# A change to a kernel

A Trainium2 kernel in raw Bass. Each change is traced through the code before it is run; then its result is given, and at the end why.

## The inputs

From the reference program:

~~~python
kernel_name = 'mk_metaformer_d1_conv_nchw256_r4_a75307'
~~~

The reference program's inputs, by name, type and shape:

~~~text
x: float32 [32, 64, 56, 56]
L0_conv_weight: float32 [64, 64, 3, 3]
L0_conv_gamma: float32 [64]
L0_conv_beta: float32 [64]
L0_ffn_Wr: float32 [64, 8]
L0_ffn_br: float32 [8]
L0_ffn_W1: float32 [8, 64, 64]
L0_ffn_b1: float32 [8, 64]
L0_ffn_g1: float32 [8, 64]
L0_ffn_be1: float32 [8, 64]
L0_ffn_m1: float32 [8, 64]
L0_ffn_v1: float32 [8, 64]
L0_ffn_W2: float32 [8, 64, 64]
L0_ffn_b2: float32 [8, 64]
L0_ffn_g2: float32 [8, 64]
L0_ffn_be2: float32 [8, 64]
L0_ffn_m2: float32 [8, 64]
L0_ffn_v2: float32 [8, 64]
L0_ffn_Wo: float32 [8, 64, 64]
L0_ffn_bo: float32 [8, 64]
~~~

## The kernel

This version passes the check below. Parts that the changes do not touch are left out, as marked.

~~~python
from contextlib import ExitStack
import concourse.bass as bass
from concourse import mybir
F32 = mybir.dt.float32
F32R = mybir.dt.float32r
F16 = mybir.dt.float16
BF16 = mybir.dt.bfloat16
I32 = mybir.dt.int32
ALU = mybir.AluOpType
ACT = mybir.ActivationFunctionType
AX = mybir.AxisListType
P = 128
B, C, H, W = 32, 64, 56, 56
# ... lines 14 to 24 stand in the diff
NG = BG * W
QUADS = E // 4
UNITS = G * QUADS
POINTS = 6
LN_EPS, BN1_EPS, BNF_EPS = 1e-5, 1e-5, 1e-3
EXP_MASK = 0x7F800000
SQRT2 = 2.0 ** 0.5
class Schedule:
    def __init__(self, t, x1, centre, power, var, root, square, inv, logits, gate, turn, wb):
# ... lines 34 to 59 stand in the diff
        wr = sb("wr", [P, E], F32)
        brb = sb("brb", [W, 2, E], F32)
        bias = sb("bias", [P, 2, PAIRS], F32)
        negb2 = sb("negb2", [P, PAIRS], F32)
        expert_const = sb("expert_const", [C, P], F32)
        gate_w = sb("gate_w", [C, C], F32)
        wT = sb("wT", [C, W], F32)
        bn = sb("bn", [P, 17], F32)
        SCALE, OFFSET, SW, OFFSET1 = bn[:, 0:1], bn[:, 1:2], bn[:, 2:3], bn[:, 16:17]
        gb = sb("gb", [P, 2], F32)
        fold = ExitStack()
        rows = sb("rows", [P, 4, E * C], F32, fold)
        cols = sb("cols", [P, 6, 2, PAIRS], F32, fold)
        wraw = sb("wraw", [P, E, C], F32, fold)
        w2raw = sb("w2raw", [P, PAIRS, C], F32, fold)
        c2sel = sb("c2sel", [P, PAIRS, 2, 2 * E], F32, fold)
        tmp = sb("tmp", [P, 2, E * C], F32, fold)
        fold.close()
# ... lines 78 to 91 stand in the diff
        o = sb("o", [P, B, W], F32)
        t = sb("t", [P, G, NG], F32)
        xc = sb("xc", [P, 2, STEPS, 2, NG], F32)
        spread = sb("spread", [P, STEPS, 2, NG], F32)
        rs = sb("rs", [P, NG], F32)
        sq = sb("sq", [P, NG], F32)
        vareps = sb("vareps", [P, NG], F32)
        upper = sb("upper", [P, NG], F32)
        placed = sb("placed", [C, PAIRS * 2, W], F32)
# ... lines 101 to 108 left out
        ps = ctx.enter_context(nc.psum_tensor("ps", [P, 8, 512], F32))
        L1_BANKS, L2_BANKS, ACC_BANKS = 0, (2, 4), 6
        s_cw = sem("s_cw")
        s_ffn = sem("s_ffn")
        s_w2 = sem("s_w2")
        s_const = sem("s_const")
        s_zero = sem("s_zero")
        s_dve = sem("s_dve")
        f_pool = sem("f_pool")
        f_act = sem("f_act")
        f_dve = sem("f_dve")
# ... lines 120 to 132 stand in the diff
        t_done = sem("t_done")
        x1_done = sem("x1_done")
        centre_done = sem("centre_done")
        xc_kept = sem("xc_kept")
        xc_done = sem("xc_done")
        var_done = sem("var_done")
        var_read = sem("var_read")
        root_steps = sem("root_steps")
        root_done = sem("root_done")
# ... lines 142 to 147 left out
        logits_done = sem("logits_done")
# ... lines 149 to 164 left out
        z2_full = [sem(f"z2_full{i}") for i in range(2)]
        v_done = [sem(f"v_done{i}") for i in range(2)]
        centre_free = sem("centre_free")
        logits_free = sem("logits_free")
        turn_free = sem("turn_free")
        wb_free = sem("wb_free")
        l1_free = sem("l1_free")
        l2_free = sem("l2_free")
        l3_free = sem("l3_free")
        l3_done = sem("l3_done")
        upper_done = sem("upper_done")
# ... lines 176 to 184 stand in the diff
        STEADY = Schedule(
            t=(12, 15, 18, 21), x1=(20, 24, 26, 32), centre=(31, 43), power=(33, 45),
            var=52, root=54, square=57, inv=(60, 62), logits=87, gate=90, turn=93, wb=95)
        AHEAD = Schedule(
            t=(0, 0, 0, 0), x1=(0, 0, 0, 0), centre=(1, 2), power=(1, 2),
            var=3, root=3, square=3, inv=(3, 3), logits=5, gate=5, turn=5, wb=5)
        def places_at(when, h):
            return [g for g in range(len(when)) if when[g] == h]
        def body_of_chunks(chunk):
            for k in range(RP):
                chunk(k, k % 2, k == 0, min(RP - 1 - k, 2))
        def prep_point(prep, k, s, left, half):
            if left:
                prep(STEADY, k + 1, 1 - s, half + HALVES)
            if left > 1:
                prep(STEADY, k + 2, s, half)
        def prep_ahead(prep):
            for h in range(AHEAD.logits):
                prep(AHEAD, 0, 0, h)
# ... lines 204 to 216 stand in the diff
                for s in stored:
                    sp.sem_inc(s, 16)
# ... lines 219 to 241 stand in the diff
                            sp.wait_ge(x_loaded[p], 32)
                        load_half(q, q, p)
                def spread_rs(q, s):
                    sp.wait_ge(rs_done, q + 1)
                    for i in range(2 * STEPS):
                        sp.dma_start(rs_rows[s, :, i // 2, i % 2], rs[32 * i:32 * i + 2, :]).then_inc(rs_kept, 16)
                    sp.wait_ge(rs_kept, 32 * STEPS * q + 32 * STEPS)
                    for p in range(STEPS):
                        for h in range(2):
                            sp.dma_start(spread[64 * h:64 * h + 64, p],
# ... lines 252 to 261 stand in the diff
                        sp.wait_ge(x1g_done, G * k + 2)
                        load_half(k + 2, s, 0)
                    if not first:
                        store(k - 1, G - 1)
                    if left > 1:
                        sp.wait_ge(x1g_done, G * k + G)
                        load_half(k + 2, s, 1)
                    if left:
                        spread_rs(k + 1, 1 - s)
                    for g in range(G - 1):
                        store(k, g)
                    if not left:
# ... lines 274 to 276 left out
                for s in stored:
                    sp.wait_ge(s, 32 * RP + 16)
            @block.gpsimd
            def _(pool):
                for s, n in (*((u, 1) for u in u_done), (feat_done, 1)):
                    pool.sem_inc(s, n)
                nc.gpsimd.memset(ident[:], 0.0).then_inc(s_const, 1)
                nc.gpsimd.memset(halves[:], 0.0).then_inc(s_const, 1)
                nc.gpsimd.memset(ones64[:], 0.0)
                nc.gpsimd.memset(var_ones[:], 0.0)
                pool.wait_ge(s_const, 2)
                nc.gpsimd.affine_select(out=ident[:], in_=ident[:], compare_op=ALU.not_equal, fill=1.0, base=0,
                                        pattern=[[-1, P]], channel_multiplier=1).then_inc(s_const, 1)
                for n, base in enumerate((0, C, -C)):
                    pool.wait_ge(s_const, 3 + n)
                    nc.gpsimd.affine_select(out=halves[:], in_=halves[:], compare_op=ALU.not_equal, fill=0.5, base=base,
                                            pattern=[[-1, P]], channel_multiplier=1).then_inc(s_const, 1)
                for h in range(2):
                    pool.wait_ge(s_const, 6 + h)
                    nc.gpsimd.memset(ones64[64 * h:64 * h + 64, 64 * h:64 * h + 64], 1.0 / C).then_inc(s_const, 1)
                for h in range(2):
# ... lines 298 to 303 stand in the diff
                    dma(cols[:, i, 0, :], vec.rearrange("(q two) h -> (two h) q", two=2), allow_slow_non_contiguous=True).then_inc(s_ffn, 16)
                for i, vec in enumerate((g2, v2, b2, m2, be2)):
                    for hi in range(2):
                        dma(cols[64 * hi:64 * hi + 64, i, 1, :], vec.rearrange("(t n) h -> t h n", t=2)[hi], allow_slow_non_contiguous=True).then_inc(s_ffn, 16)
                for hi in range(2):
                    dma(wraw[64 * hi:64 * hi + 64], W1.rearrange("e d h -> d e h")).then_inc(s_ffn, 16)
                    dma(wo[64 * hi:64 * hi + 64], Wo.rearrange("(t n) h c -> t h n c", t=2)[hi]).then_inc(s_ffn, 16)
                dma(gb[0:64, 1:2], beta.rearrange("(c o) -> c o", o=1)).then_inc(s_ffn, 16)
                dma(gb[64:128, 1:2], beta.rearrange("(c o) -> c o", o=1)).then_inc(s_ffn, 16)
                for hi in range(2):
                    dma(brb[:, hi, :], br.rearrange("(o e) -> o e", o=1).broadcast_to([W, E])).then_inc(s_ffn, 16)
                dma(w2raw[:], W2.rearrange("(q two) h k -> (two h) q k", two=2)).then_inc(s_w2, 16)
                pool.wait_ge(s_zero, 2)
                for hi in range(2):
                    dma(wr[64 * hi:64 * hi + 64, :], Wr).then_inc(s_ffn, 16)
                    dma(expert_const[E * hi:E * hi + E, 64 * hi:64 * hi + 64], bo).then_inc(s_w2, 16)
# ... lines 320 to 325 left out
                def inverse_root(var, first):
                    step(T.tensor_tensor(var, var, first, ALU.mult))
                    step(T.tensor_tensor(var, var, first, ALU.mult))
                    step(T.tensor_scalar(var, var, -0.5, 1.5, ALU.mult, ALU.add))
                    step(T.tensor_tensor(first, first, var, ALU.mult))
# ... lines 331 to 339 left out
                step(T.tensor_tensor(col(2), col(2), col(3), ALU.subtract))
                step(T.tensor_scalar(wr[:], wr[:], 1.0 / B, None, ALU.mult))
# ... lines 342 to 350 left out
                for n in range(PAIRS):
                    for hi in range(2):
                        half = slice(64 * hi, 64 * hi + 64)
                        e = PAIRS * hi + n
                        step(T.tensor_copy(c2sel[half, n].rearrange("p a e -> p (a e)")[:, e:e + 3 * E + 1:3 * E],
                                           bias[half, 1, n:n + 1].broadcast_to([C, 2])))
# ... lines 357 to 359 left out
                for hi in range(2):
                    half = slice(64 * hi, 64 * hi + 64)
                    step(T.tensor_tensor(w2[half], w2raw[half],
                                         row(2)[half].rearrange("p (q two k) -> p q two k", two=2, k=C)[:, :, hi, :], ALU.mult))
# ... lines 364 to 367 left out
                def feature(q, s):
                    for p in range(STEPS):
                        pool.wait_ge(u_done[p], q + 2)
                    pool.wait_ge(logits_done, q + 1)
                    nc.gpsimd.tensor_tensor(feat2[:], xc[:, s, 0], xc[:, s, 1], ALU.add).then_inc(p_feat, 1)
                    for n, half in enumerate((NG // 2, NG // 4)):
                        pool.wait_ge(p_feat, FEAT_STEPS * q + n + 1)
                        nc.gpsimd.tensor_tensor(feat2[:, :, 0:half], feat2[:, :, 0:half], feat2[:, :, half:2 * half], ALU.add).then_inc(p_feat, 1)
                    pool.wait_ge(p_feat, FEAT_STEPS * q + FEAT_STEPS)
                    nc.gpsimd.tensor_tensor(feat[:], feat2[:, :, 0:W], feat2[:, :, W:2 * W], ALU.add).then_inc(feat_done, 1)
                def add_const(k, s, g):
# ... lines 379 to 381 left out
                    images = slice(BG * g, BG * g + BG)
                    nc.gpsimd.tensor_tensor(o[:, images, :], xin[:, s, images, :], gconst[:, s:s + 1, :].broadcast_to([P, BG, W]),
                                            ALU.add).then_inc(x1g_done, 1)
                def add_upper(k, g):
                    pool.wait_ge(upper_done, G * k + g + 2)
# ... lines 387 to 389 left out
                def chunk(k, s, first, left):
                    for g in range(G - 1):
                        add_const(k, s, g)
                    if not first:
# ... lines 394 to 396 left out
                    if left:
                        for p in range(STEPS):
                            norm(k + 1, 1 - s, p)
                        feature(k + 1, 1 - s)
                    add_upper(k, 1)
                    add_upper(k, 2)
                    if not left:
                        add_upper(k, G - 1)
                for p in range(STEPS):
                    norm(0, 0, p)
                feature(0, 0)
# ... lines 408 to 449 stand in the diff
                    pe.wait_ge(u_done[g // 2], k + 2)
                    if i:
                        pe.wait_ge(h_done[0], unit + 1)
                    elif not (isinstance(k, int) and k == 0 and u == 0):
                        pe.wait_ge(h_done[1], unit)
                    pe.sem_inc(l1_free, 1)
                    for two in range(2):
                        for ab in range(2):
                            half = slice(64 * ab, 64 * ab + 64)
                            last = mm(ps[64 * two:64 * two + 64, L1_BANKS + ab, 0:NG], w1[half, P * q + C * two:P * q + C * two + C],
                                      xc[half, s, g // 2, ab ^ (g % 2), :], start=True, stop=True)
                    last.then_inc(z1_full[i], 1)
                def layer2(k, u, ab, first, left):
# ... lines 463 to 469 left out
                    if ab == 0 and u == 1 and left:
                        pe.wait_ge(var_read, k + 2)
                    if ab == 0 and u == UNITS - 1 and left:
                        pe.wait_ge(logits_read, k + 2)
                    if ab == 1 and left > 1 and u in (5, 7):
                        pe.wait_ge(xc_kept, STEPS * k + 2 * STEPS + (1 if u == 5 else 2))
                    pe.sem_inc(l2_free, 1)
                    for low, i in ((0, 0), (1, 1), (0, 1), (1, 0)):
                        rows_ = slice(64 * low, 64 * low + 64)
                        last = mm(ps[64 * i:64 * i + 64, L2_BANKS[ab] + low, 0:NG], w2[rows_, Q + QUADS * i, :],
                                  h[rows_, u % 2, i, ab, :], start=True, stop=True)
                    last.then_inc(z2_full[ab], 1)
                def layer3(k, u, d):
                    unit, g, Q = UNITS * k + u, u // QUADS, u % QUADS
                    if d == 0:
                        for ab in range(2):
                            pe.wait_ge(v_done[ab], unit + 2)
                        if Q == 0:
                            pe.wait_ge(out_done, G * k + g + 1)
                            pe.wait_ge(upper_done, G * k + g + 1)
                        pe.sem_inc(l3_free, 1)
                    for low, par in ((0, 0), (1, 1), (0, 1), (1, 0)):
                        rows_ = slice(64 * low, 64 * low + 64)
                        last = mm(ps[64 * par:64 * par + 64, ACC_BANKS + low, 0:NG], wo[rows_, 2 * Q + d, :],
                                  v[rows_, u % 2, par ^ (g % 2), d, :], start=(Q == 0 and d == 0), stop=(Q == QUADS - 1 and d == 1))
                    if d:
                        last.then_inc(l3_done, 1)
                def prep(at, q, s, h):
                    Y, Z = L2_BANKS
                    for p in places_at(at.centre, h):
                        pe.wait_ge(x1_done, G * q + 2 * p + 2 + G)
                        if at is AHEAD or isinstance(q, int) and q == 1:
# ... lines 502 to 505 left out
                        pe.sem_inc(centre_free, 1)
                        for low, high in ((0, 0), (1, 1), (0, 1), (1, 0)):
                            rows_ = slice(64 * low, 64 * low + 64)
                            g = 2 * p + (low ^ high)
                            last = mm(ps[64 * high:64 * high + 64, Z + low, 0:NG], centre64[rows_, :],
                                      xin[rows_, s, BG * g:BG * g + BG, :], start=True, stop=True)
                        last.then_inc(centre_done, 1)
                    if h == at.var:
                        pe.wait_ge(xc_done, STEPS * q + STEPS)
                        if at is STEADY:
                            pe.wait_ge(v_done[0], UNITS * (q - 1) + 2)
                        for i in range(2 * STEPS):
                            last = mm(ps[32 * i:32 * i + 32, Y, 0:NG], var_ones[:], spread[:, i // 2, i % 2, :], start=True, stop=True)
                        last.then_inc(var_done, 1)
                    if h == at.logits:
                        pe.wait_ge(feat_done, q + 2)
                        if at is STEADY:
# ... lines 523 to 525 left out
                        pe.sem_inc(logits_free, 1)
                        for par in range(2):
                            for low in range(2):
                                rows_ = slice(64 * low, 64 * low + 64)
                                last = mm(ps[0:W, Y + low, E * par:E * par + E], feat[rows_, par, :], wr[rows_, :], start=True, stop=True)
                        last.then_inc(logits_done, 1)
                    if h == at.turn:
                        pe.wait_ge(gate_done, q + 1)
                        if at is STEADY:
                            pe.wait_ge(v_done[0], UNITS * (q - 1) + UNITS - 1 + 2)
                        pe.sem_inc(turn_free, 1)
                        mm(ps[0:C, Y, 0:W], gate_w[:], ident[0:C, 0:W], start=True, stop=True).then_inc(wT_full, 1)
                    if h == at.wb:
                        pe.wait_ge(placed_done, q + 1)
                        pe.wait_ge(wT_done, q + 1)
                        pe.sem_inc(wb_free, 1)
                        for hi in range(2):
                            last = mm(ps[64 * hi:64 * hi + 64, Y + 1, 0:NG], to_half[:, hi, :], placed[:].rearrange("p a w -> p (a w)"),
                                      start=True, stop=True)
                        last.then_inc(wb_full, 1)
                        for par in range(2):
                            last = mm(ps[64 * par:64 * par + 64, Y, 0:W], expert_const[:, 64 * par:64 * par + 64], wT[:], start=True, stop=True)
                        last.then_inc(g_full, 1)
                def chunk(k, s, first, left):
                    for u in range(UNITS):
                        following = (k, s, u + 1) if u + 1 < UNITS else (k + 1, 1 - s, 0)
                        before = (k, u - 1) if u else (k - 1, UNITS - 1)
                        some_follows = left or u + 1 < UNITS
                        some_before = u or not first
                        if some_follows:
                            layer1(*following, 0)
                        prep_point(prep, k, s, left, POINTS * u)
                        layer2(k, u, 0, first, left)
                        prep_point(prep, k, s, left, POINTS * u + 1)
                        if some_before:
                            layer3(*before, 0)
                        prep_point(prep, k, s, left, POINTS * u + 2)
                        if some_follows:
                            layer1(*following, 1)
                        prep_point(prep, k, s, left, POINTS * u + 3)
                        layer2(k, u, 1, first, left)
                        prep_point(prep, k, s, left, POINTS * u + 4)
                        if some_before:
                            layer3(*before, 1)
                        prep_point(prep, k, s, left, POINTS * u + 5)
                    if not left:
# ... lines 572 to 575 left out
                for a in range(2):
                    for n in range(PAIRS):
                        last = mm(ps[0:2 * E, ACC_BANKS, C * a:C * a + C], c2sel[:, n, a, :], wo[:, n, :], start=(n == 0), stop=(n == PAIRS - 1))
                last.then_inc(s_pe, 1)
                for i in range(2):
                    layer1(0, 0, 0, i)
                prep_early(prep, 0, HALVES)
                pe.wait_ge(f_dve, 1)
                prep(AHEAD, 0, 0, AHEAD.logits)
# ... lines 585 to 619 stand in the diff
                    for var, first in ((rows[:, 1, :], tmp[:, 0, :]), (cols[:, 1], cols[:, 5]), (rows[:, 3, :], tmp[:, 1, :])):
                        A(first, var, ACT.Ln).then_inc(f_act, 1)
# ... lines 622 to 630 stand in the diff
                    unit, q = UNITS * k + u, u % QUADS + QUADS * i
                    act.wait_ge(z1_full[i], unit + 1)
                    if not (isinstance(k, int) and k == 0 and u == 0):
                        act.wait_ge(z2_full[1], unit)
                    A(h[:, u % 2, i], ps[:, L1_BANKS:L1_BANKS + 2, 0:NG], ACT.Relu, bias=bias[:, 0, q:q + 1]).then_inc(h_done[i], 1)
                def take_upper(k, g):
                    act.wait_ge(l3_done, UNITS * k + QUADS * g + QUADS + RING2)
                    if not (isinstance(k, int) and k == 0 and g == 0):
                        act.wait_ge(sum_done, G * k + g)
                    A(upper[:], ps[:, ACC_BANKS + 1, 0:NG], ACT.Copy).then_inc(upper_done, 1)
                def prep(at, q, s, h):
                    Y, Z = L2_BANKS
                    if h == at.gate:
                        act.wait_ge(gate_sub, q + 1)
                        A(gate_e[:], gate[:], ACT.Exp).then_inc(gate_exp, 1)
                    for p in places_at(at.centre, h):
                        act.wait_ge(centre_done, STEPS * q + p + 1)
                        A(xc[:, s, p], ps[:, Z:Z + 2, 0:NG], ACT.Copy).then_inc(xc_kept, 1)
                    for p in places_at(at.power, h):
                        act.wait_ge(xc_kept, STEPS * q + p + 1)
                        act.wait_ge(u_done[p], q + 1)
                        A(spread[:, p], xc[:, s, p], ACT.Square).then_inc(xc_done, 1)
                    for g in places_at(at.t, h):
                        act.wait_ge(x1_done, G * q + g + 1)
                        yq = y[:, q, BG * g:BG * g + BG, :] if isinstance(q, int) else \
                            y[:, bass.ds(q, 1), BG * g:BG * g + BG, :].rearrange("p o b w -> p (o b) w")
                        A(t[:, g].rearrange("p (b w) -> p b w", w=W), yq, ACT.Relu, bias=OFFSET1, scale=SCALE).then_inc(t_done, 1)
                    if h == at.var:
                        act.wait_ge(var_done, q + 1)
                        A(rs[:], ps[:, Y, 0:NG], ACT.Ln, bias=LN_EPS).then_inc(root_steps, 1)
                        A(vareps[:], ps[:, Y, 0:NG], ACT.Copy, bias=LN_EPS).then_inc(var_read, 1)
                    if h == at.root:
                        act.wait_ge(root_steps, 2 * q + 1)
                        A(rs[:], rs[:], ACT.Exp, scale=-0.5).then_inc(root_steps, 1)
                    if h == at.square:
                        act.wait_ge(root_steps, 2 * q + 2)
                        A(sq[:], rs[:], ACT.Square).then_inc(root_done, 1)
                    if h == at.turn:
                        act.wait_ge(wT_full, q + 1)
                        act.wait_ge(placed_done, q + 1)
                        A(wT[0:2 * E, :], ps[0:2 * E, Y, 0:W], ACT.Copy).then_inc(wT_done, 1)
                    if h == at.wb:
                        act.wait_ge(wb_full, q + 1)
                        A(wb[:, s].rearrange("p a b w -> p (a b w)"), ps[:, Y + 1, 0:NG], ACT.Copy).then_inc(wb_done, 1)
                        act.wait_ge(g_full, q + 1)
                        A(gconst[:, s, :], ps[:, Y, 0:W], ACT.Copy, bias=-1.0).then_inc(g_done, 1)
                def chunk(k, s, first, left):
                    for u in range(UNITS):
                        following = (k, u + 1) if u + 1 < UNITS else (k + 1, 0)
                        if u == 1 and not first:
# ... lines 681 to 683 left out
                        for i in range(2):
                            if left or u + 1 < UNITS:
                                layer1_out(*following, i)
                            for p in range(POINTS // 2):
                                prep_point(prep, k, s, left, POINTS * u + POINTS // 2 * i + p)
                    if not left:
# ... lines 690 to 692 left out
                prep_early(prep, 0, STEADY.centre[0])
                for i in range(2):
                    layer1_out(0, 0, i)
                prep_early(prep, STEADY.centre[0], HALVES)
                prep(AHEAD, 0, 0, AHEAD.logits)
                body_of_chunks(chunk)
            @block.vector
            def _(dve):
# ... lines 701 to 714 stand in the diff
                    ins.then_inc(s_dve, 1)
                    dve.wait_ge(s_dve, count[0])
                dve.wait_ge(s_cw, 16 * N_CW)
                dve.wait_ge(s_zero, 2)
                cflat = cwt[:].rearrange("p a b c -> p (a b c)")
                step(V.tensor_reduce(bn[:, 3:4], cflat, AX.X, ALU.add))
                step(V.tensor_scalar(bn[:, 3:4], bn[:, 3:4], 1.0 / (C * TAPS), None, ALU.mult))
                step(V.tensor_scalar(cflat, cflat, bn[:, 3:4], None, ALU.subtract))
                step(V.tensor_tensor(cwa[:], cflat, cflat, ALU.mult))
                step(V.tensor_reduce(bn[:, 7:8], cwa[:], AX.X, ALU.add))
                dve.wait_ge(s_const, 8)
                step(V.tensor_copy(identb[:], ident[0:64, 0:64]))
                places = ident[0:C, 0:2 * E].rearrange("p (a h n) -> p a h n", a=2, h=2)
                step(V.tensor_reduce(to_half4[:].rearrange("p a h -> p (a h)"), ident[0:C, 0:2 * E].rearrange("p (r n) -> p r n", n=PAIRS), AX.X, ALU.add))
                step(V.tensor_tensor(to_half4[:, 0, :], to_half4[:, 0, :], to_half4[:, 1, :], ALU.add))
                for hi in range(2):
                    V.tensor_copy(to_half[:, hi, :], to_half4[:, 0, hi:hi + 1].broadcast_to([C, C]))
# ... lines 732 to 779 stand in the diff
                V.tensor_scalar(bn[:, 13:14], ps[:, 0, 1:2], SW, None, ALU.mult).then_inc(d_bn, 1)
                dve.wait_ge(d_bn, 1)
                V.tensor_scalar(bn[:, 10:11], var, SW, BN1_EPS, ALU.mult, ALU.add).then_inc(a_stats, 1)
                dve.wait_ge(s_act, 4)
                V.reciprocal(bn[:, 15:16], bn[:, 11:12]).then_inc(d_bn, 1)
                dve.wait_ge(d_bn, 2)
                V.tensor_scalar(bn[:, 14:15], bn[:, 15:16], SW, None, ALU.mult).then_inc(d_bn, 1)
                dve.wait_ge(d_bn, 3)
# ... lines 788 to 791 left out
                V.tensor_tensor(OFFSET, gb[:, 1:2], bn[:, 14:15], ALU.subtract).then_inc(d_bn, 1)
                dve.wait_ge(d_bn, 6)
                V.tensor_scalar(OFFSET1, OFFSET, 1.0, None, ALU.add).then_inc(s_bn, 1)
                def layer2_out(k, s, u, ab):
# ... lines 796 to 798 left out
                    dve.wait_ge(z2_full[ab], unit + 2)
                    if ab == 0:
                        dve.wait_ge(l3_done, unit + 1)
                    par = ab ^ (g % 2)
                    for d in range(2):
                        n = 2 * Q + d
                        last = V.scalar_tensor_tensor(out=v[:, u % 2, ab, d, :].rearrange("p (b w) -> p b w", w=W),
                                                      in0=ps[:, L2_BANKS[ab] + d, 0:NG].rearrange("p (b w) -> p b w", w=W), scalar=negb2[:, n:n + 1],
                                                      in1=wb[:, s, n, par:par + 1, :].broadcast_to([P, BG, W]),
                                                      op0=ALU.max, op1=ALU.mult)
                    last.then_inc(v_done[ab], 1)
                def add_out(k, g):
                    dve.wait_ge(l3_done, UNITS * k + QUADS * g + QUADS + RING2)
                    dve.wait_ge(x1g_done, G * k + g + 1)
                    og = o[:, BG * g:BG * g + BG, :].rearrange("p b w -> p (b w)")
                    V.tensor_tensor(og, ps[:, ACC_BANKS, 0:NG], og, ALU.add).then_inc(out_done, 1)
                GATE_STEPS, RS_STEPS = 4, 2
                def prep(at, q, s, h):
                    Y, Z = L2_BANKS
                    for g in places_at(at.x1, h):
                        if g % 2 == 0:
                            dve.wait_ge(x_loaded[g // 2], 32 * q + 32)
                        dve.wait_ge(t_done, G * q + g + 1)
                        xg = xin[:, s, BG * g:BG * g + BG, :]
                        V.scalar_tensor_tensor(out=xg, in0=t[:, g].rearrange("p (b w) -> p b w", w=W), scalar=2.0, in1=xg,
                                               op0=ALU.min, op1=ALU.add).then_inc(x1_done, 1)
                    if h == at.inv[0]:
# ... lines 826 to 828 left out
                    if h == at.inv[1]:
# ... lines 830 to 833 left out
                    if h == at.logits:
                        dve.wait_ge(logits_done, q + 2)
                        lower, higher = (ps[0:W, Y + i, 0:2 * E] for i in range(2))
# ... lines 837 to 840 left out
                    if h == at.gate:
# ... lines 842 to 844 left out
                        V.tensor_tensor(gate[:], gate[:], gate_s[:, :, 0:1].broadcast_to([W, 2, E]), ALU.subtract).then_inc(gate_sub, 1)
# ... lines 846 to 852 left out
                    if h == at.turn:
                        dve.wait_ge(wT_full, q + 1)
                        V.tensor_tensor(placed[:], ps[0:C, Y:Y + 1, 0:W].broadcast_to([C, 2 * PAIRS, W]),
                                        own_place[:].rearrange("p n a -> p (n a)").rearrange("p (j o) -> p j o", o=1).broadcast_to([C, 2 * PAIRS, W]),
                                        ALU.mult).then_inc(placed_done, 1)
                def chunk(k, s, first, left):
                    for u in range(UNITS):
                        if u == 1 and not first:
# ... lines 861 to 863 left out
                        prep_point(prep, k, s, left, POINTS * u)
                        layer2_out(k, s, u, 0)
                        for p in range(1, POINTS - 1):
                            prep_point(prep, k, s, left, POINTS * u + p)
                        layer2_out(k, s, u, 1)
                    if not left:
# ... lines 870 to 873 left out
                V.tensor_tensor(expert_const[0:2 * E, :], expert_const[0:2 * E, :], ps[0:2 * E, ACC_BANKS, 0:P], ALU.add).then_inc(f_dve, 1)
# ... lines 875 to 879 left out
def kernel(**inputs):
# ... lines 881 to 889 left out
    args.append(nc.dram_tensor("out", (B, C, H, W), F32, kind="ExternalOutput").ap())
# ... lines 891 to 893 left out
~~~

## The check

Each version is built for the chip and then run in the instruction-level simulator with its race detector on. The run must end, and the outputs must be finite and agree with the reference within bounds. A version can fail by a data race, a semaphore race, a deadlock, NaN or inf, wrong values, a read of memory that it has not written, or a refusal by the build. The simulator fills memory that was never written with NaN and refuses most reads of bytes that still belong to an earlier tile.

## Change 1, to the kernel above

~~~diff
--- before.py
+++ after.py
@@ -14,11 +14,15 @@
 E = 8
 PAIRS = E // 2
 RP = H // 2
-SLOTS = RP + 1
-TAPS = 9
+KERNEL = 3
+TAPS = KERNEL * KERNEL
 GA = 4
 KG = RP // GA
-XRING = 4
+NA = KG * W
+TWOS = B // 2
+XRING = 3
+SRING = 2
+TILES = ((0, 0), (1, 1), (0, 1), (1, 0))
 STEPS = 2
 G = 4
 BG = B // G
@@ -34,26 +38,22 @@
         self.t, self.x1, self.centre, self.power = t, x1, centre, power
         self.var, self.root, self.square, self.inv = var, root, square, inv
         self.logits, self.gate, self.turn, self.wb = logits, gate, turn, wb
-def slot_group(i):
-    return (0 if i == 0 else KG * i + 1), KG * (i + 1) + 1
 def metaformer_kernel(nc, x, cw, gamma, beta, Wr, br, W1, b1, g1, be1, m1, v1, W2, b2, g2, be2, m2, v2, Wo, bo, out):
     with ExitStack() as ctx:
         def sb(name, shape, dt, to=ctx):
             return to.enter_context(nc.sbuf_tensor(name, shape, dt))
         def sem(name):
             return ctx.enter_context(nc.semaphore(name))
-        XIN_OVER = -(-2 * B // SLOTS)
         y = sb("y", [P, RP, B, W], F16)
         ident = sb("ident", [P, P], F32)
         ones64 = sb("ones64", [P, P], F32)
-        centre = sb("centre", [P, P], F32R)
         var_ones = sb("var_ones", [P, 32], F32)
         centre64 = sb("centre64", [P, C], F32)
         to_half = sb("to_half", [C, 2, C], F32)
         to_half4 = sb("to_half4", [C, 2, 2], F32)
         own_place = sb("own_place", [C, PAIRS, 2], F32)
         halves = sb("halves", [P, P], F32)
-        convw = sb("convw", [P, 3, 2, P], BF16)
+        convw = sb("convw", [P, TAPS, C], BF16)
         w1 = sb("w1", [P, E * C], F32)
         w2 = sb("w2", [P, PAIRS, C], F32)
         wo = sb("wo", [P, PAIRS, C], F32)
@@ -78,14 +78,12 @@
         h = sb("h", [P, 2, 2, 2, NG], F32)
         v = sb("v", [P, 2, 2, 2, NG], F32)
         early = ExitStack()
-        xa = sb("xa", [P, XRING, SLOTS, W], F32, early)
-        xhi = sb("xhi", [P, 2, SLOTS, W], F32R, early)
-        xlo = sb("xlo", [P, 2, SLOTS, W], F32R, early)
-        sgn = sb("sgn", [P, 2, SLOTS, W + 2], BF16, early)
+        xa = sb("xa", [P, XRING, 2, GA, NA], F32, early)
+        sgn = sb("sgn", [P, SRING, H + 2, W + 2], BF16, early)
         stats = sb("stats", [P, B, GA, 6], F32, early)
         cwt = sb("cwt", [P, C, 3, 3], F32, early)
         cwa = sb("cwa", [P, C * TAPS], F32, early)
-        cwsign = sb("cwsign", [C, 3, 5, C], BF16, early)
+        cwsign = sb("cwsign", [C, KERNEL, KERNEL, C], BF16, early)
         identb = sb("identb", [C, C], BF16, early)
         early.close()
         xin = sb("xin", [P, 2, B, W], F32)
@@ -120,13 +118,13 @@
         s_act = sem("s_act")
         s_pe = sem("s_pe")
         s_xa = [sem(f"s_xa{i}") for i in range(XRING)]
-        a_hi = sem("a_hi")
-        a_split = sem("a_split")
         a_centred = sem("a_centred")
         a_signed = sem("a_signed")
         a_conv = sem("a_conv")
         a_kept = sem("a_kept")
         a_stats = sem("a_stats")
+        a_free = sem("a_free")
+        s_centre = sem("s_centre")
         d_bn = sem("d_bn")
         s_bn = sem("s_bn")
         x_loaded = [sem(f"x_loaded{p}") for p in range(STEPS)]
@@ -176,9 +174,12 @@
         out_done = sem("out_done")
         sum_done = sem("sum_done")
         stored = [sem(f"stored{g}") for g in range(G)]
-        RING2, RINGA, RINGS = 2, GA, 2 * GA
-        x_pairs = x.rearrange("b c (k two) w -> b c k two w", two=2)
+        RING2 = 2
+        A_BANKS, CONV_BANKS = (0, 2), (4, 6)
         N_CW, N_W2, N_FFN = 4, 3, 29
+        def xa_slot(m):
+            return (m + XRING - 1) % XRING
+        N_XA = 64
         FOLD_VAR = 3
         FOLD_ALL = 34
         HALVES = POINTS * UNITS
@@ -204,13 +205,6 @@
         def prep_early(prep, first, end):
             for h in range(first, end):
                 prep(STEADY, 1, 1, h)
-        def body_of_images(eng, image, between=lambda: None):
-            with eng.Fori(0, B // XRING - 1) as r:
-                for i in range(XRING):
-                    image(XRING * r + i, i, r, 0)
-            between()
-            for i in range(XRING):
-                image(B - XRING + i, i, B // XRING - 1, XRING - 1 - i)
         with nc.Block() as block:
             @block.sync
             def _(sp):
@@ -219,23 +213,20 @@
                 for h in range(2):
                     sp.dma_start(cwt[64 * h:64 * h + 64], cw).then_inc(s_cw, 16)
                     sp.dma_start(gb[64 * h:64 * h + 64, 0:1], gamma.rearrange("(c o) -> c o", o=1)).then_inc(s_cw, 16)
-                def load_image(b, slot):
-                    xb = x_pairs[b] if isinstance(b, int) else x_pairs[bass.ds(b, 1)].rearrange("o c k t w -> (o c) k t w")
-                    sp.dma_start(xa[0:64, slot, 1:SLOTS, :], xb[:, :, 1, :]).then_inc(s_xa[slot], 16)
-                    sp.dma_start(xa[64:128, slot, 0:RP, :], xb[:, :, 0, :]).then_inc(s_xa[slot], 16)
-                sp.wait_ge(s_zero, 1)
-                for b in range(XRING):
-                    load_image(b, b)
-                with sp.Fori(0, B // XRING - 1) as r:
-                    for i in range(XRING):
-                        sp.wait_ge(a_split, XRING * r + i + 1)
-                        load_image(XRING * r + XRING + i, i)
+                def load_images(m):
+                    if m >= XRING:
+                        sp.wait_ge(a_centred, GA * (m - XRING) + GA)
+                    for n in range(2):
+                        for h in range(2):
+                            xb = x[2 * m + (n ^ h), :, RP * h:RP * h + RP, :].rearrange("c k w -> c (k w)")
+                            sp.dma_start(xa[64 * h:64 * h + 64, xa_slot(m), n].rearrange("p g e -> p (g e)"), xb).then_inc(s_xa[xa_slot(m)], 16)
+                for m in range(TWOS):
+                    load_images(m)
                 def load_half(q, s, p):
                     images = slice(2 * BG * p, 2 * BG * p + 2 * BG)
-                    xq = x[images, :, bass.ds(2 * q, 2), :] if not isinstance(q, int) else x[images, :, 2 * q:2 * q + 2, :]
                     for h in range(2):
-                        sp.dma_start(xin[64 * h:64 * h + 64, s, images], xq[:, :, h, :].rearrange("b c w -> c b w")).then_inc(x_loaded[p], 16)
-                sp.wait_ge(a_split, B - XRING + XIN_OVER)
+                        sp.dma_start(xin[64 * h:64 * h + 64, s, images], x[images, :, RP * h + q, :].rearrange("b c w -> c b w")).then_inc(x_loaded[p], 16)
+                sp.wait_ge(a_centred, GA * (TWOS - 1))
                 for q in range(2):
                     for p in range(STEPS):
                         if q:
@@ -252,10 +243,9 @@
                                          rs_rows[s, h, p:p + 1].broadcast_to([C, 2, NG])).then_inc(rb_loaded[p], 16)
                 def store(k, g):
                     images = slice(BG * g, BG * g + BG)
-                    oq = out[images, :, bass.ds(2 * k, 2), :] if not isinstance(k, int) else out[images, :, 2 * k:2 * k + 2, :]
                     sp.wait_ge(sum_done, G * k + g + 1)
                     for h in range(2):
-                        sp.dma_start(oq[:, :, h, :].rearrange("b c w -> c b w"),
+                        sp.dma_start(out[images, :, RP * h + k, :].rearrange("b c w -> c b w"),
                                      o[64 * h:64 * h + 64, images]).then_inc(stored[g], 16)
                 def chunk(k, s, first, left):
                     if left > 1:
@@ -298,6 +288,7 @@
                     pool.wait_ge(s_const, 8 + h)
                     nc.gpsimd.memset(var_ones[64 * h:64 * h + 64, h:h + 3:2], 1.0 / C).then_inc(s_const, 1)
                 dma = pool.dma_start
+                pool.wait_ge(s_xa[xa_slot(0)], N_XA)
                 for i, vec in enumerate((g1, v1, g2, v2)):
                     dma(rows[:, i, :], vec.rearrange("(o e) h -> o (e h)", o=1).broadcast_to([P, E * C])).then_inc(s_ffn, 16)
                 for i, vec in enumerate((g1, v1, b1, m1, be1)):
@@ -408,42 +399,49 @@
                 body_of_chunks(chunk)
             @block.tensor
             def _(pe):
-                for s, n in ((a_conv, RINGS), (z2_full[0], 1), (z2_full[1], 1), (l3_done, RING2), (logits_done, 1)):
+                for s, n in ((z2_full[0], 1), (z2_full[1], 1), (l3_done, RING2), (logits_done, 1)):
                     pe.sem_inc(s, n)
                 mm = nc.tensor.matmul
                 pe.wait_ge(s_act, 2)
-                for kx in range(3):
-                    for n, first in enumerate((1, 0, 3, 2)):
-                        at = ps[:, kx // 2, 256 * (kx % 2) + 64 * n:256 * (kx % 2) + 64 * n + 64]
-                        last = mm(at, cwsign[:, kx, first:first + 2, :].rearrange("p a c -> p (a c)"), identb[:], start=True, stop=True)
+                for tap in range(TAPS):
+                    for hi in range(2):
+                        last = mm(ps[64 * hi:64 * hi + 64, CONV_BANKS[1] + tap // 8, C * (tap % 8):C * (tap % 8) + C], cwsign[:, tap // KERNEL, tap % KERNEL, :], identb[:],
+                                  start=True, stop=True)
                 last.then_inc(s_pe, 1)
-                def centre_image(b, i):
-                    pe.wait_ge(a_split, b + 1)
+                def centre_images(m, g):
+                    if g == 0:
+                        pe.wait_ge(s_xa[xa_slot(m)], N_XA * (m // XRING) + N_XA)
+                    pe.wait_ge(a_signed, GA * m + g + 1)
+                    pe.sem_inc(a_free, 1)
+                    for low, high in TILES:
+                        rows_ = slice(64 * low, 64 * low + 64)
+                        last = mm(ps[64 * high:64 * high + 64, A_BANKS[g % 2] + low, 0:NA], centre64[rows_, :],
+                                  xa[rows_, xa_slot(m), low ^ high, g, :], start=True, stop=True)
+                    last.then_inc(a_centred, 1)
+                def conv_images(m, g):
+                    if g == 0:
+                        pe.wait_ge(a_signed, GA * m + GA + 2)
+                    pe.wait_ge(a_kept, GA * m + g + 1)
+                    pe.sem_inc(a_free, 1)
+                    for tap in range(TAPS):
+                        ky, kx = tap // KERNEL, tap % KERNEL
+                        for low, high in TILES:
+                            rows_ = slice(64 * low, 64 * low + 64)
+                            top = RP * high + KG * g + ky
+                            last = mm(ps[64 * high:64 * high + 64, CONV_BANKS[g % 2] + low, 0:NA], convw[rows_, tap, :],
+                                      sgn[rows_, m % SRING, top:top + KG, kx:kx + W], start=(tap == 0), stop=(tap == TAPS - 1))
+                    last.then_inc(a_conv, 1)
+                pe.wait_ge(s_centre, 1)
+                for g in range(GA):
+                    centre_images(0, g)
+                pe.wait_ge(s_act, 3)
+                for m in range(TWOS):
                     for g in range(GA):
-                        lo, hi = slot_group(g)
-                        pe.wait_ge(a_signed, GA * b + g + 1)
-                        at = ps[:, g, 0:(hi - lo) * W]
-                        mm(at, centre[:], xhi[:, i % 2, lo:hi, :], start=True, stop=False)
-                        mm(at, centre[:], xlo[:, i % 2, lo:hi, :], start=False, stop=True).then_inc(a_centred, 1)
-                def conv_image(b, i):
-                    for g in range(GA):
-                        pe.wait_ge(a_signed, GA * b + g + 1 + RINGA)
-                        pe.wait_ge(a_kept, GA * b + g + 1)
-                        at = ps[:, GA + g, 0:KG * W]
-                        for kx in range(3):
-                            for nxt in range(2):
-                                last = mm(at, convw[:, kx, nxt, :], sgn[:, i % 2, KG * g + nxt:KG * g + nxt + KG, kx:kx + W],
-                                          start=(kx + nxt == 0), stop=(kx + nxt == 3))
-                        last.then_inc(a_conv, 1)
-                pe.wait_ge(s_act, 3)
-                centre_image(0, 0)
-                def image(b, i, r, left):
-                    if not isinstance(b, int) or left:
-                        centre_image(b + 1, i + 1)
-                    conv_image(b, i)
-                body_of_images(pe, image)
+                        if m + 1 < TWOS:
+                            centre_images(m + 1, g)
+                        conv_images(m, g)
                 for n in range(2):
-                    pe.wait_ge(a_stats, B + 1 + 3 * n)
+                    pe.wait_ge(a_stats, TWOS + 1 + 3 * n)
                     mm(ps[:, 0, n:n + 1], halves[:], bn[:, 4 + n:5 + n], start=True, stop=True).then_inc(s_pe, 1)
                 def layer1(k, s, u, i):
                     unit, g, q = UNITS * k + u, u // QUADS, u % QUADS + QUADS * i
@@ -585,35 +583,27 @@
                 body_of_chunks(chunk)
             @block.scalar
             def _(act):
-                for s, n in ((a_signed, RINGA), (a_kept, RINGA), (upper_done, 1)):
+                for s, n in ((a_signed, 2), (a_kept, 2), (upper_done, 1)):
                     act.sem_inc(s, n)
                 A = nc.scalar.activation
                 act.wait_ge(s_dve, 6)
                 A(bn[:, 8:9], bn[:, 7:8], ACT.Sqrt, scale=1.0 / (C * TAPS - 1)).then_inc(s_act, 1)
-                A(cwsign[:, :, 1:4, :], cwt[0:64].rearrange("p ci ky kx -> p kx ky ci"), ACT.Sign).then_inc(s_act, 1)
+                A(cwsign[:], cwt[0:64].rearrange("p ci ky kx -> p ky kx ci"), ACT.Sign).then_inc(s_act, 1)
                 act.preload_act_table_set("natural_log_exp_and_others")
                 act.wait_ge(s_pe, 1)
-                A(convw[:, 0:2].rearrange("p k a m -> p (k a m)"), ps[:, 0, :], ACT.Copy)
-                A(convw[:, 2].rearrange("p a m -> p (a m)"), ps[:, 1, 0:256], ACT.Copy).then_inc(s_act, 1)
-                def sign_image(b, i):
-                    act.wait_ge(a_conv, GA * b + GA)
-                    for g in range(GA):
-                        lo, hi = slot_group(g)
-                        act.wait_ge(a_centred, GA * b + g + 1)
-                        A(sgn[:, i % 2, lo:hi, 1:W + 1], ps[:, g, 0:(hi - lo) * W].rearrange("p (k w) -> p k w", w=W),
-                          ACT.Sign).then_inc(a_signed, 1)
-                def keep_image(b):
-                    for g in range(GA):
-                        act.wait_ge(a_conv, GA * b + g + 1 + RINGS)
-                        yb = y[:, KG * g:KG * g + KG, b, :] if isinstance(b, int) else \
-                            y[:, KG * g:KG * g + KG, bass.ds(b, 1), :].rearrange("p k o w -> p (k o) w")
-                        A(yb, ps[:, GA + g, 0:KG * W].rearrange("p (k w) -> p k w", w=W), ACT.Copy).then_inc(a_kept, 1)
-                act.wait_ge(s_zero, 2)
-                sign_image(0, 0)
-                def image(b, i, r, left):
-                    if not isinstance(b, int) or left:
-                        sign_image(b + 1, i + 1)
-                    keep_image(b)
+                A(convw[:, 0:8].rearrange("p t c -> p (t c)"), ps[:, CONV_BANKS[1], :], ACT.Copy)
+                A(convw[:, 8], ps[:, CONV_BANKS[1] + 1, 0:C], ACT.Copy).then_inc(s_act, 1)
+                def sign_images(m, g):
+                    if g == 0 and m >= SRING:
+                        act.wait_ge(a_conv, GA * (m - SRING) + GA)
+                    act.wait_ge(a_centred, GA * m + g + 1)
+                    rows_ = sgn[:, m % SRING, 1:H + 1, 1:W + 1].rearrange("p (two k) w -> p two k w", two=2)
+                    A(rows_[:, :, KG * g:KG * g + KG, :], ps[:, A_BANKS[g % 2]:A_BANKS[g % 2] + 2, 0:NA].rearrange("p a (k w) -> p a k w", w=W),
+                      ACT.Sign).then_inc(a_signed, 1)
+                def keep_images(m, g):
+                    act.wait_ge(a_conv, GA * m + g + 1)
+                    A(y[:, KG * g:KG * g + KG, 2 * m:2 * m + 2, :].rearrange("p k b w -> p b k w"),
+                      ps[:, CONV_BANKS[g % 2]:CONV_BANKS[g % 2] + 2, 0:NA].rearrange("p b (k w) -> p b k w", w=W), ACT.Copy).then_inc(a_kept, 1)
                 def fold_roots():
                     act.wait_ge(f_pool, FOLD_VAR)
                     count = 0
@@ -622,9 +612,18 @@
                         act.wait_ge(f_act, count + 1)
                         A(first, first, ACT.Exp, scale=-0.5).then_inc(f_act, 1)
                         count += 2
-                body_of_images(act, image, fold_roots)
+                act.wait_ge(s_zero, 2)
+                for g in range(GA):
+                    sign_images(0, g)
+                for m in range(TWOS):
+                    for g in range(GA):
+                        if m + 1 < TWOS:
+                            sign_images(m + 1, g)
+                        keep_images(m, g)
+                    if m == TWOS // 2:
+                        fold_roots()
                 act.preload_act_table_set("sqrt_and_others")
-                act.wait_ge(a_stats, B + 5)
+                act.wait_ge(a_stats, TWOS + 5)
                 A(bn[:, 11:12], bn[:, 10:11], ACT.Sqrt).then_inc(s_act, 1)
                 act.preload_act_table_set("natural_log_exp_and_others")
                 def layer1_out(k, u, i):
@@ -701,14 +700,11 @@
                 V = nc.vector
                 for s, n in ((v_done[0], 1), (v_done[1], 1), (out_done, 1), (x1_done, G)):
                     dve.sem_inc(s, n)
-                V.memset(xa[:, :, 0:1, :], 0.0)
-                V.memset(xa[:, :, RP:SLOTS, :], 0.0).then_inc(s_zero, 1)
                 V.memset(sgn[:], 0.0)
                 V.memset(gate_w[:], 0.0)
                 V.memset(wT[:], 0.0)
                 V.memset(expert_const[:], 0.0)
-                V.memset(c2sel[:], 0.0)
-                V.memset(cwsign[:], 0.0).then_inc(s_zero, 1)
+                V.memset(c2sel[:], 0.0).then_inc(s_zero, 2)
                 count = [0]
                 def step(ins):
                     count[0] += 1
@@ -732,48 +728,31 @@
                 V.tensor_tensor(own_place[:].rearrange("p n a -> p a n"), places[:, :, 0, :], places[:, :, 1, :], ALU.add)
                 for hi in range(2):
                     half = slice(64 * hi, 64 * hi + 64)
-                    V.tensor_tensor(centre64[half, :], ident[half, half], ones64[half, half], ALU.subtract)
-                V.tensor_tensor(centre[:], ident[:], ones64[:], ALU.subtract)
-                def split(b, i, r):
-                    s4 = i % XRING
-                    dve.wait_ge(s_xa[s4], 32 * (r + i // XRING) + 32)
-                    if not (isinstance(b, int) and b < 2):
-                        dve.wait_ge(a_centred, GA * b - GA)
-                    V.tensor_copy(xhi[:, i % 2], xa[:, s4]).then_inc(a_hi, 1)
-                    dve.wait_ge(a_hi, b + 1)
-                    V.tensor_tensor(xlo[:, i % 2], xa[:, s4], xhi[:, i % 2].bitcast(F32), ALU.subtract).then_inc(a_split, 1)
-                def image_stats(b):
-                    for g in range(GA):
-                        dve.wait_ge(a_kept, GA * b + g + 1 + RINGA)
-                        k = slice(KG * g, KG * g + KG)
-                        if isinstance(b, int):
-                            yb, sb_ = y[:, k, b, :], stats[:, b, g, :]
-                        else:
-                            yb = y[:, k, bass.ds(b, 1), :].rearrange("p k o w -> p (k o) w")
-                            sb_ = stats[:, bass.ds(b, 1), g, :].rearrange("p o s -> p (o s)")
-                        last = V.bn_stats(sb_, yb)
-                    last.then_inc(a_stats, 1)
-                split(0, 0, 0)
-                split(1, 1, 0)
+                    last = V.tensor_tensor(centre64[half, :], ident[half, half], ones64[half, half], ALU.subtract)
+                last.then_inc(s_centre, 1)
+                def image_stats(m, g):
+                    dve.wait_ge(a_kept, GA * m + g + 3)
+                    for b in range(2 * m, 2 * m + 2):
+                        last = V.bn_stats(stats[:, b, g, :], y[:, KG * g:KG * g + KG, b, :])
+                    if g == GA - 1:
+                        last.then_inc(a_stats, 1)
                 step(V.scalar_tensor_tensor(out=cwa[:], in0=cflat, scalar=-1.0, in1=cflat, op0=ALU.mult, op1=ALU.max))
                 step(V.tensor_reduce(bn[:, 9:10], cwa[:], AX.X, ALU.add))
                 dve.wait_ge(s_act, 1)
                 step(V.reciprocal(SW, bn[:, 8:9]))
                 step(V.tensor_scalar(bn[:, 9:10], bn[:, 9:10], SW, SQRT2 / (C * TAPS), ALU.mult, ALU.mult))
                 step(V.tensor_scalar(SW.bitcast(I32), bn[:, 9:10].bitcast(I32), EXP_MASK, None, ALU.bitwise_and))
-                def image(b, i, r, left):
-                    if not isinstance(b, int) or left >= 2:
-                        split(b + 2, i + 2, r)
-                    image_stats(b)
-                body_of_images(dve, image)
+                for m in range(TWOS):
+                    for g in range(GA):
+                        image_stats(m, g)
                 mean, var = bn[:, 12:13], bn[:, 13:14]
-                dve.wait_ge(a_stats, B)
+                dve.wait_ge(a_stats, TWOS)
                 V.bn_aggr(bn[:, 4:6], stats[:].rearrange("p b g s -> p (b g s)")).then_inc(a_stats, 1)
                 dve.wait_ge(s_pe, 2)
                 V.tensor_copy(mean, ps[:, 0, 0:1]).then_inc(a_stats, 1)
-                dve.wait_ge(a_stats, B + 2)
+                dve.wait_ge(a_stats, TWOS + 2)
                 V.tensor_tensor(bn[:, 14:15], bn[:, 4:5], mean, ALU.subtract).then_inc(a_stats, 1)
-                dve.wait_ge(a_stats, B + 3)
+                dve.wait_ge(a_stats, TWOS + 3)
                 V.scalar_tensor_tensor(out=bn[:, 5:6], in0=bn[:, 14:15], scalar=bn[:, 14:15], in1=bn[:, 5:6],
                                        op0=ALU.mult, op1=ALU.add).then_inc(a_stats, 1)
                 dve.wait_ge(s_pe, 3)
~~~

### Trace

1. Hunks in order.
 - Constants: `SLOTS` goes; `NA`=392, `TWOS`=16, `XRING`=3, `SRING`=2 and `TILES` come.
 - `slot_group`, `XIN_OVER` and `centre` go; `convw` becomes [P,9,64].
 - Early buffers: `xa` [P,3,2,4,392], `sgn` [P,2,58,58], smaller `cwsign`; `xhi`/`xlo` go.
 - Semaphores: `a_hi`, `a_split` go; `a_free`, `s_centre` come. `A_BANKS` (0,2), `CONV_BANKS` (4,6), `xa_slot`, `N_XA`.
 - `body_of_images` goes.
 - SP: `load_images`, `load_half` and `store` use rows `RP*h+q`.
 - Pool: one wait on `s_xa`.
 - PE: transposes, `centre_images`, `conv_images`.
 - ACT: `convw` copies, `sign_images`, `keep_images`, `fold_roots` moved.
 - DVE: memsets, `s_centre`, `image_stats`, `a_stats` counts.

2. Space. Early bytes per partition before: 25984+12992+12992+6728+3072+2304+2304+1920+128=68424. After: 37632+13456+3072+2304+2304+1152+128=60048. `convw` and `centre` shrink too, so space closes.

3. Does `xin` overwrite live `xa`? Both start where `early` starts. `xin` is 2·32·56·4=14336 bytes. One `xa` slot is 12544, so `xin` covers slot 0 and 1792 bytes of slot 1. `xa_slot(m)` gives m=0→2, 1→0, 2→1, 13→0, 14→1, 15→2. SP waits `a_centred` ≥ 4·15=60, which covers m=0..14, so slots 0 and 1 are finished; only slot 2, from byte 25088, still waits for m=15. `t` (21504..28672) reaches slot 2, but ACT writes `t` after `act.wait_ge(a_stats, TWOS + 5)`, when all images are done. That closes it.

4. Load ring. For m=3 SP waits `a_centred` ≥ 4, the end of m=0, which used slot 2. For m=15 it waits ≥ 52, the end of m=12, also slot 2. Each load posts four DMAs of 16, so 64. PE waits `N_XA * (m // XRING) + N_XA`: m=0,1,2 wait for 64 on slots 2,0,1; m=3 waits for 128 on slot 2; m=15 waits for 384 on slot 2 (six loads). Can later loads fill an earlier count? The Trainium skill's DMA page warns that two DMAs sharing a semaphore make partial values meaningless. Here the next load into a slot is issued only after PE has consumed the full 64, so every waited count is a full one. Pool's wait for 64 on slot 2 is likewise met only by m=0's four; SP needs nothing from Pool first, so no cycle forms.

5. Are the `xa` bytes all written? The zeroed edge rows are gone, and so is the SP wait on `s_zero`. Each slot has n=0,1 and h=0,1, with 28·56=1568=4·392 elements per partition: every byte is loaded.

6. Image mapping. Half h at index n holds image 2m+(n^h), rows 28h on. `centre_images` reads half `low` at index low^high: image 2m+high, spatial half low. It lands in partitions 64·high, bank +low. `sign_images` maps bank a to `two`, so `sgn` has image parity in partitions and spatial half in rows. `conv_images` reads parity `low` at `RP * high + KG * g + ky` and writes partitions 64·high, bank +low. `keep_images` maps bank b to image 2m+b. So `y` has spatial half in partitions, which agrees with `RP * h + q` in `load_half` and `RP * h + k` in `store`. The last slice is top=28+21+2=51 to 58, inside 58 rows; kx goes to 2+56=58.

7. Weights. The transposes compute `cwsign[co,ci].T @ identb`, giving [ci,co] for each half. Tap t≤7 fills bank 6 in 64-column blocks, tap 8 bank 7 columns 0:64. ACT reads exactly those. `cwsign` is [C,3,3,C] and fully written by the Sign, so its removed memset leaves no hole. Each transpose has `start=True`; the PSUM page says that this clears bits, not data, and nothing accumulates there.

8. PSUM row tiles. Could two row tiles write one bank at once? In `TILES` the bank offset equals `low`, the row tile, so (0,0) and (0,1) write bank +0 and (1,1), (1,0) write bank +1. The four accumulation groups, interleaved over nine taps, lie in distinct bank × quadrant pairs, so no `start` at tap 0 clears another's bits.

9. Bank reuse for centring. With c=4m+g, PE waits `a_signed` ≥ c+1, preset 2, hence c−1 signs, which includes index c−2, the previous user of that bank pair. Trip c=2 waits for 3: sign 0. Trip c=63 waits for 64: 62 signs, through index 61. Conv uses `a_kept` the same way; c=0,1 pass on the preset. Banks 6 and 7 first hold transposes; PE waits `s_act` ≥ 3, ACT's copies, before any conv. Closed.

10. `sgn` reuse and deadlock. conv(m,0) waits `a_signed` ≥ 4m+6, less preset 2, so all signs of m. ACT's sign(m',0) for m'≥2 waits `a_conv` ≥ 4(m'−2)+4. First trips: PE centres m=0; ACT signs m=0; PE centre(1,0) needs 3 signs, conv(0,0) needs 4; ACT sign(1,0), then keep(0,0) on `a_conv` ≥ 1. Middle m=7: sign(8,0) needs `a_conv` ≥ 28, conv(6,3), which ACT's preceding keep(6,3) already awaited. Last, m=15: no centre; conv(15,0) needs 66, all 64 signs. The removed `a_conv` preset matches waits that no longer add RINGS. `a_free` is never waited on.

11. Pads and `s_zero`. `sgn` is zeroed first, and the last memset now posts `then_inc(s_zero, 2)`; ACT waits 2 before signing, Pool before DMA into `expert_const`. The skill says compute semaphores increment by 1; is 2 refused? In passing lines larger steps appear only through `sem_inc`, so this rests on the builder. The skill's page shows DMA completions of 16 but states no refusal for an engine instruction's 2. A small residual risk remains.

12. Centring operand. `centre64` is written after `dve.wait_ge(s_const, 8)`, which covers `ident` and both `ones64` blocks. `s_centre` rides the second half's write and PE waits for it. Matmul operands are fp32 in SBUF with N=392 ≤ 512; dropping the hi/lo pair loses no fp32 input bits.

13. Statistics. DVE waits `a_kept` ≥ 4m+g+3, that is preset 2 plus that keep. Each m adds one to `a_stats`: 16, then bn_aggr 17, mean 18, difference 19, variance 20, `bn[:, 10:11]` 21. PE waits 17 and 20, ACT 21. PE's write to bank 0 follows 17, after all signs. Every count agrees.

14. `fold_roots` at m=8. It waits `f_pool` ≥ 3. Pool's printed prerequisites are `s_xa`, `s_zero`, `s_const` and its own DMAs; the intervening Pool lines are left out. No printed prerequisite needs later ACT work. Its buffers lie in the fold region under `h`/`v`, 16064 bytes against 28672, clear of `early`.

15. Weighing. No fault follows from the printed lines. The riskiest new access is the `xin` load over `xa` while m=15 is pending; `sp.wait_ge(a_centred, GA * (TWOS - 1))` with slot 2 for m=15 closes it. What remains is the increment of 2 and unseen lines. The forecast is a pass.

Verdict before the run: it passes the check (chance of passing: 88 in 100).

### Result

The version passed the check. It also gave the right result on a Trainium2 chip.

## Why change 1 passed

A near version failed with a data race:

~~~text
PsumBankConflict: PSUM bank conflict (core 0): PE WRITE(ps) and the earlier PE WRITE(ps) both use PSUM bank 1, partitions 64-95, and nothing orders them: the earlier instruction is PE instruction #18 and engine PE is only synchronized with PE instructions through #0. PSUM collision: two Tensor Engine matmuls from different row tiles (stationary operands at SBUF partitions 0 and 64, tiling mode 64x64) write the same PSUM bank quadrant (partitions 64-127 and 64-127) without ordering. The PE array runs different row tiles of one tiling mode concurrently; on trn2 this is NRT error 1004 (PSUM_COLLISION) at 4 or more fp32 columns per matmul and silently wrong sums at 1-2 columns.
[cut]
~~~

From that version to this one:

~~~diff
--- before.py
+++ after.py
@@ -406,5 +406,5 @@
                 for tap in range(TAPS):
                     for hi in range(2):
-                        last = mm(ps[64 * hi:64 * hi + 64, tap // 8, C * (tap % 8):C * (tap % 8) + C], cwsign[:, tap // KERNEL, tap % KERNEL, :], identb[:],
+                        last = mm(ps[64 * hi:64 * hi + 64, CONV_BANKS[1] + tap // 8, C * (tap % 8):C * (tap % 8) + C], cwsign[:, tap // KERNEL, tap % KERNEL, :], identb[:],
                                   start=True, stop=True)
                 last.then_inc(s_pe, 1)
@@ -592,6 +592,6 @@
                 act.preload_act_table_set("natural_log_exp_and_others")
                 act.wait_ge(s_pe, 1)
-                A(convw[:, 0:8].rearrange("p t c -> p (t c)"), ps[:, 0, :], ACT.Copy)
-                A(convw[:, 8], ps[:, 1, 0:C], ACT.Copy).then_inc(s_act, 1)
+                A(convw[:, 0:8].rearrange("p t c -> p (t c)"), ps[:, CONV_BANKS[1], :], ACT.Copy)
+                A(convw[:, 8], ps[:, CONV_BANKS[1] + 1, 0:C], ACT.Copy).then_inc(s_act, 1)
                 def sign_images(m, g):
                     if g == 0 and m >= SRING:
~~~

The place where it could most easily have broken is the start of PE's work. The 18 transposes into `convw`'s staging banks use stationary `cwsign` at partition 0, and both `hi` values write. The first centring matmuls follow behind only `pe.wait_ge(s_centre, 1)`, the `s_xa` wait for the loaded images and the `a_signed` wait that its preset meets. None of them shows that the transposes have finished.

In the near version tap 8 went to bank 1 (`tap // 8`). The tile (1, 1) of `centre_images(0, 0)` also writes bank 1, at partitions 64 to 127, from row tile 64. The message reports that pair of row tiles, bank and partitions; its instruction #18 is likely the tap 8, `hi` = 1 transpose.

Here `CONV_BANKS[1] + tap // 8` puts the transposes in banks 6 and 7, while centring uses banks 0 to 3. Conv does write 6 and 7, but only after `pe.wait_ge(s_act, 3)`, which follows ACT's copies, themselves behind `s_pe`. The kernel before the change kept the transposes in banks 0 and 1, and its `pe.wait_ge(s_act, 3)` stood before `centre_image(0, 0)`.

The rule is on the PSUM page and in the message: different row tiles of one tiling mode may not write one bank × quadrant at once. That ACT's copies of banks 0 and 1 were also unordered with centring in the near version was not run separately.

The trace in hindsight. The forecast was right. Steps 7 to 9 decide it: step 7 puts the transposes in banks 6 and 7, step 8 pairs bank offset with row tile, and step 9 has "PE waits `s_act` ≥ 3" before conv. No step compares the transposes with the centring that starts before that wait; the disjoint banks are left unsaid, and step 15 names `xin` over `xa` as riskiest instead.

Step 11 is false in "larger steps appear only through `sem_inc`": passing DMAs use `.then_inc(s_ffn, 16)`. The result settles its doubt: the build takes `then_inc(s_zero, 2)`. The other counts hold on recount, among them 68424, 60048, 384 and 21. Step 14 rests on left-out Pool lines.

To carry over. When a change lets PE start new matmuls before a wait that used to cover earlier ones, compare the banks, quadrants and row tiles of both groups, one-time setup transposes included.
